# Final residual sum and layer norm: one PSUM bank per chunk, with three chunks summed wholly on the tensor engine

A Trainium2 kernel in raw Bass, reviewed for correctness before it was run.

## The reference

~~~python
import numpy as np
import jax
import jax.numpy as jnp
def _softmax(x, axis=-1):
    return jax.nn.softmax(x, axis=axis)
def _gelu(x):
    return jax.nn.gelu(x, approximate=True)
def _silu(x):
    return jax.nn.silu(x)
def _sigmoid(x):
    return jax.nn.sigmoid(x)
def _layernorm(x, axis=-1, eps=1e-05):
    m = jnp.mean(x, axis=axis, keepdims=True)
    v = jnp.var(x, axis=axis, keepdims=True)
    return (x - m) / jnp.sqrt(v + eps)
def _scatter_add(tgt, idx, src, axis=0):
    return tgt.at[idx].add(src)
def _segment_sum(src, seg, n):
    return jax.ops.segment_sum(src, seg, n)
kernel_name = 'mk_seq_postln_d1_jaxref_r8_c46488'
def setup_inputs(seed: int=0):
    np.random.seed(seed)
    _w = jnp.asarray
    def _L0_attn_setup():
        import jax, jax.numpy as jnp
        import numpy as np
        B, L, D_MODEL, D_STATE, D_HIDDEN = (4, 512, 128, 32, 512)
        RMIN, RMAX, MAX_PHASE = (0.8, 0.95, 2.0 * np.pi)
        def _lru_scan(lam, Bu):
            lam_b = jnp.broadcast_to(lam, Bu.shape)
            def comb(a, b):
                return (a[0] * b[0], b[0] * a[1] + b[1])
            _, states = jax.lax.associative_scan(comb, (lam_b, Bu), axis=1)
            return states
        def _reference_tuple_inner(x3d, nu_log, theta_log, B_re, B_im, C_re, C_im, D_mat, W1, W2, res_logit):
            lam = jnp.exp(-jnp.exp(nu_log) + 1j * jnp.exp(theta_log))
            gamma = jnp.sqrt(1.0 - jnp.abs(lam) ** 2)
            Bn = gamma[:, None] * (B_re + 1j * B_im)
            Bu = jnp.einsum('bld,nd->bln', x3d.astype(jnp.complex64), Bn)
            states = _lru_scan(lam.astype(jnp.complex64), Bu)
            y = jnp.einsum('bln,mn->blm', states, C_re + 1j * C_im).real + jnp.einsum('bld,md->blm', x3d, D_mat)
            z = jax.nn.gelu(y @ W1) @ W2
            out = x3d + jax.nn.sigmoid(res_logit) * z
            st = states[:, -1]
            return (out, st)
        key = jax.random.key(seed)
        ks = jax.random.split(key, 10)
        u1 = jax.random.uniform(ks[0], (D_STATE,))
        u2 = jax.random.uniform(ks[1], (D_STATE,))
        nu_log = jnp.log(-0.5 * jnp.log(u1 * (RMAX ** 2 - RMIN ** 2) + RMIN ** 2))
        theta_log = jnp.log(MAX_PHASE * u2)
        B_re = jax.random.normal(ks[2], (D_STATE, D_MODEL)) / np.sqrt(2.0 * D_MODEL)
        B_im = jax.random.normal(ks[3], (D_STATE, D_MODEL)) / np.sqrt(2.0 * D_MODEL)
        C_re = jax.random.normal(ks[4], (D_MODEL, D_STATE)) / np.sqrt(D_STATE)
        C_im = jax.random.normal(ks[5], (D_MODEL, D_STATE)) / np.sqrt(D_STATE)
        D_mat = jax.random.normal(ks[6], (D_MODEL, D_MODEL)) / np.sqrt(D_MODEL)
        W1 = jax.random.normal(ks[7], (D_MODEL, D_HIDDEN)) * np.sqrt(2.0 / D_MODEL)
        W2 = jax.random.normal(ks[8], (D_HIDDEN, D_MODEL)) * np.sqrt(2.0 / D_HIDDEN)
        res_logit = jnp.asarray(-1.0, dtype=jnp.float32)
        x3d = jax.random.normal(ks[9], (B, L, D_MODEL), dtype=jnp.float32)
        return {'x3d': x3d, 'nu_log': nu_log, 'theta_log': theta_log, 'B_re': B_re, 'B_im': B_im, 'C_re': C_re, 'C_im': C_im, 'D_mat': D_mat, 'W1': W1, 'W2': W2, 'res_logit': res_logit}
    _L0_attn_in = _L0_attn_setup()
    def _L0_ffn_setup():
        import jax, jax.numpy as jnp
        import numpy as np
        TOP_K = 2
        key = jax.random.key(seed)
        ks = jax.random.split(key, 6)
        B, S, D, E, H = (4, 256, 128, 8, 512)
        x = jax.random.normal(ks[0], (B, S, D), dtype=jnp.float32)
        Wg = jax.random.normal(ks[1], (D, E), dtype=jnp.float32) * 0.02
        W1 = jax.random.normal(ks[2], (E, D, H), dtype=jnp.float32) * 0.02
        b1 = jnp.zeros((E, H), dtype=jnp.float32)
        W2 = jax.random.normal(ks[3], (E, H, D), dtype=jnp.float32) * 0.02
        b2 = jnp.zeros((E, D), dtype=jnp.float32)
        return {'x': x, 'Wg': Wg, 'W1': W1, 'b1': b1, 'W2': W2, 'b2': b2}
    _L0_ffn_in = _L0_ffn_setup()
    _d = {'L0_attn_x3d': _L0_attn_in['x3d'], 'L0_attn_nu_log': _L0_attn_in['nu_log'], 'L0_attn_theta_log': _L0_attn_in['theta_log'], 'L0_attn_B_re': _L0_attn_in['B_re'], 'L0_attn_B_im': _L0_attn_in['B_im'], 'L0_attn_C_re': _L0_attn_in['C_re'], 'L0_attn_C_im': _L0_attn_in['C_im'], 'L0_attn_D_mat': _L0_attn_in['D_mat'], 'L0_attn_W1': _L0_attn_in['W1'], 'L0_attn_W2': _L0_attn_in['W2'], 'L0_attn_res_logit': _L0_attn_in['res_logit'], 'L0_ffn_Wg': _L0_ffn_in['Wg'], 'L0_ffn_W1': _L0_ffn_in['W1'], 'L0_ffn_b1': _L0_ffn_in['b1'], 'L0_ffn_W2': _L0_ffn_in['W2'], 'L0_ffn_b2': _L0_ffn_in['b2']}
    _x0 = _d['L0_attn_x3d']
    _d['L0_attn_x3d'] = jax.random.normal(jax.random.fold_in(jax.random.key(seed), 1), (16, 256, 128), dtype=_x0.dtype)
    del _x0
    return _d
def reference(L0_attn_x3d, L0_attn_nu_log, L0_attn_theta_log, L0_attn_B_re, L0_attn_B_im, L0_attn_C_re, L0_attn_C_im, L0_attn_D_mat, L0_attn_W1, L0_attn_W2, L0_attn_res_logit, L0_ffn_Wg, L0_ffn_W1, L0_ffn_b1, L0_ffn_W2, L0_ffn_b2):
    def _L0_attn_ref(x3d, nu_log, theta_log, B_re, B_im, C_re, C_im, D_mat, W1, W2, res_logit):
        import jax, jax.numpy as jnp
        import numpy as np
        B, L, D_MODEL, D_STATE, D_HIDDEN = (4, 512, 128, 32, 512)
        RMIN, RMAX, MAX_PHASE = (0.8, 0.95, 2.0 * np.pi)
        def _lru_scan(lam, Bu):
            lam_b = jnp.broadcast_to(lam, Bu.shape)
            def comb(a, b):
                return (a[0] * b[0], b[0] * a[1] + b[1])
            _, states = jax.lax.associative_scan(comb, (lam_b, Bu), axis=1)
            return states
        def _reference_tuple_inner(x3d, nu_log, theta_log, B_re, B_im, C_re, C_im, D_mat, W1, W2, res_logit):
            lam = jnp.exp(-jnp.exp(nu_log) + 1j * jnp.exp(theta_log))
            gamma = jnp.sqrt(1.0 - jnp.abs(lam) ** 2)
            Bn = gamma[:, None] * (B_re + 1j * B_im)
            Bu = jnp.einsum('bld,nd->bln', x3d.astype(jnp.complex64), Bn)
            states = _lru_scan(lam.astype(jnp.complex64), Bu)
            y = jnp.einsum('bln,mn->blm', states, C_re + 1j * C_im).real + jnp.einsum('bld,md->blm', x3d, D_mat)
            z = jax.nn.gelu(y @ W1) @ W2
            out = x3d + jax.nn.sigmoid(res_logit) * z
            st = states[:, -1]
            return (out, st)
        return _reference_tuple_inner(x3d, nu_log, theta_log, B_re, B_im, C_re, C_im, D_mat, W1, W2, res_logit)[0]
    def _L0_ffn_ref(x, Wg, W1, b1, W2, b2):
        import jax, jax.numpy as jnp
        import numpy as np
        TOP_K = 2
        B, S, D = x.shape
        E = Wg.shape[1]
        xf = x.reshape(-1, D)
        T = xf.shape[0]
        logits = xf @ Wg
        probs = jax.nn.softmax(logits, axis=-1)
        weights, indices = jax.lax.top_k(probs, TOP_K)
        cw = jnp.zeros((T, E), dtype=x.dtype).at[jnp.arange(T)[:, None], indices].set(weights)
        out = jnp.zeros_like(xf)
        for e in range(E):
            h = jax.nn.gelu(xf @ W1[e] + b1[e], approximate=False)
            y = h @ W2[e] + b2[e]
            out = out + y * cw[:, e:e + 1]
        return out.reshape(B, S, D)
    x = L0_attn_x3d
    x = _layernorm(x + _L0_attn_ref(x, L0_attn_nu_log, L0_attn_theta_log, L0_attn_B_re, L0_attn_B_im, L0_attn_C_re, L0_attn_C_im, L0_attn_D_mat, L0_attn_W1, L0_attn_W2, L0_attn_res_logit), axis=-1)
    x = _layernorm(x + _L0_ffn_ref(x, L0_ffn_Wg, L0_ffn_W1, L0_ffn_b1, L0_ffn_W2, L0_ffn_b2), axis=-1)
    return x
_drawn_inputs = setup_inputs
def setup_inputs(seed=0):
    import zlib
    import numpy as np
    out = dict(_drawn_inputs(seed))
    spreads = {'L0_ffn_b1': (0.0, 0.8), 'L0_ffn_b2': (0.0, 0.36)}
    factors = {'L0_ffn_W1': 4.673, 'L0_ffn_W2': 4.239}
    for name, (base, spread) in spreads.items():
        noise = np.random.default_rng([zlib.crc32(name.encode()), seed]).standard_normal(out[name].shape)
        drawn = base * np.exp(spread * noise) if base else spread * noise
        out[name] = jnp.asarray(drawn.astype(out[name].dtype))
    for name, factor in factors.items():
        out[name] = (out[name] * factor).astype(out[name].dtype)
    return out
~~~

## The kernel before

This version passed the check below.

Parts that the change does not touch are left out, as marked.

~~~python
from contextlib import ExitStack
import concourse.bass as bass
from concourse import mybir
P = 128
F32 = mybir.dt.float32
F32R = mybir.dt.float32r
U32 = mybir.dt.uint32
I32 = mybir.dt.int32
ALU = mybir.AluOpType
ACT = mybir.ActivationFunctionType
AX_X = mybir.AxisListType.X
D = 128
NS = 32
H = 512
HB = H // P
E = 8
CHUNK = 512
QT = CHUNK // P
ROW = D + 2
EPS = 1e-5
ROUND = 1.5 * 2.0**23
ROUND15 = 1.5 * 2.0**8
TWO_PI = 6.283185
BIG = 3.0e38
SQ = 3
SLOTS = SQ * P
GC = 2
ROUTE3 = 1
PIECES = (0, 6, 10, 13, 16)
FB = 4
YO = 20
# ... lines 32 to 35 left out
def build(nc, x, nu_log, theta_log, B_re, B_im, C_re, C_im, D_mat, W1, W2, res_logit,
          Wg, FW1, fb1, FW2, fb2, out):
    NSEQ, S, _ = x.shape
    T = NSEQ * S
    NCH = T // CHUNK
    NT = T // P
    NG = NCH // GC
    GT = GC * QT
    pairs = [2 * GT * P * (g + 1) for g in range(NG)]
    MT = (pairs[-1] + E * (SLOTS - 1)) // SLOTS
# ... lines 46 to 48 left out
    PHASES = len(ends)
    begins = [0] + ends[:-1]
    MMAX = max(b - a for a, b in zip(begins, ends))
    LATE = begins[1]
    NSL = MT * SLOTS
    CAP = T + SLOTS
    ZROW = E * CAP
# ... lines 56 to 58 left out
    with ctx:
        def sb(name, shape, dt=F32):
            return ctx.enter_context(nc.sbuf_tensor(name, shape, dt))
        def sem(name):
            return ctx.enter_context(nc.semaphore(name))
        slots_d = nc.dram_tensor("slots_d", [ZROW + SLOTS, ROW], F32, kind="Internal").ap()
        results_d = nc.dram_tensor("results_d", [NSL + 2 * T, D], F32, kind="Internal").ap()
        bank = [ctx.enter_context(nc.psum_tensor(f"bank{i}", [P, 512], F32)) for i in range(8)]
        XT_PS, BU_PS, Y_PS, Z_PS, R_PS, LG_PS = bank[0], bank[1], bank[2], bank[5], bank[6], bank[7]
        H_PS = [bank[3], bank[4]]
        XTB_PS, ZB_PS, YB_PS = bank[0], [bank[1], bank[2]], [bank[5], bank[6]]
# ... lines 70 to 73 left out
        place = sb("place", [P, 2, NT])
        dump = sb("dump", [P, MT * SQ])
        jio = sb("jio", [P, 2, MMAX])
        restart = sb("restart", [P, E * GT])
# ... lines 78 to 129 left out
        nmr = sb("nmr", [P, QT])
        rows = sb("rows", [P, 2, NT, ROW])
        bst = rows[0:E, 0].rearrange("p t r -> p (t r)")[:, 0:H + D]
        lg = sb("lg", [P, NT, E])
        m12 = sb("m12", [P, 2, GT])
# ... lines 135 to 143 left out
        den = sb("den", [P, GT])
        rden = sb("rden", [P, GT])
        cnt = sb("cnt", [P, 2, E])
        filled = sb("filled", [P, NG + 1, E])
        taken = sb("taken", [P, PHASES, E])
        tl = sb("tl", [P, 8, E])
        origin = sb("origin", [P, 2, E + 1])
        at = 2 * n + 2 * GT * (E + 1)
        cmp, cmpd = (early[:, at + i * MMAX * E:at + (i + 1) * MMAX * E].rearrange("p (m e) -> p m e", e=E) for i in range(2))
        ej, rj = sb("ej", [P, MMAX]), sb("rj", [P, MMAX])
        experts = sb("experts", [P, MT], I32)
        first = sb("first", [P, MT], I32)
        tails = sb("tails", [P, E], I32)
        ht_h = [h_h[:, b, 0:SLOTS] for b in range(HB)]
        ht_l = [h_l[:, b, 0:SLOTS] for b in range(HB)]
        xb = late[:, 4 * CHUNK - 2 * SQ * ROW:].rearrange("p (k q r) -> p k q r", k=2, q=SQ)
        xbt_h = [xt_h[:, k, 0:SLOTS] for k in range(2)]
        xbt_l = [xt_l[:, k, 0:SLOTS] for k in range(2)]
        yt = rt
        wslot = sb("wslot", [P, MT * SQ])
        dest = sb("dest", [P, MT * SQ], U32)
        sent = rows[:, 1].rearrange("p t r -> p (t r)")
        def both_results(c):
            home, at = (sent, c) if c < NCH // 2 else (work, c - NCH // 2)
            return home[:, 2 * at * CHUNK:2 * (at + 1) * CHUNK]
        def y01(c):
            return both_results(c).rearrange("p (q k d) -> p k q d", k=2, d=D)
        r3 = late[:, 0:FB * CHUNK].rearrange("p (k q d) -> p k q d", k=FB, q=QT)
        res = fw[:, :, :].rearrange("p e h -> p (e h)")[:, 0:NCH * CHUNK].bitcast(F32).rearrange("p (c q d) -> p c q d", c=NCH, q=QT)
        FQ = FB * QT
        f_st6 = early[:, 0:6 * FQ].rearrange("p (k q n) -> p k q n", k=FB, q=QT)
        f_mv = early[:, 6 * FQ:8 * FQ].rearrange("p (k q n) -> p k q n", k=FB, q=QT)
        f_var, f_nmean, f_rstd, f_nmr = (early[:, n * FQ:(n + 1) * FQ].rearrange("p (k q) -> p k q", k=FB) for n in range(8, 12))
        SUM_PS = [bank[i] for i in (1, 2, 0, 3, 4, 7)]
        names = """zero_ready const_ready par_loaded b_loaded aw_loaded
            exps_ready negnu_ready decay_ready om_ready gam_ready dve_link pool_link ones_ready sig_exp cs_ready
            tables_ready cc_ready setup_t setup_sb w_ready wgm_ready wgc_ready fw_hi fw_lo
            xT_ready xt_sb bu_ready p_ready u_ready q_ready y_ready y_hi y_lo
            pre_a h_act hh_ready hl_ready z_ready r_ready st_ready mv_ready ve_ready rstd_ready nmr_ready
            rt_ready row0_ready row1_ready lg_ready lg_sb
            hits_ready rank_ready rank_sb xin_ready xex_ready routed route_ready
            tails_ready tails_zero prefilled bias_loaded biasT_ready fbias_ready
            xTb_ready meta_ready w1use_ready w2use_ready xb_hi xb_lo preb_ready gelu_b hbh_ready hbh1_ready hbl_ready
            zb_ready yt_ready yT_ready yo_ready
            f_sum f_r f_st f_mv f_ve f_rstd f_nmr f_res f_res_last""".split()
        sm = {n: sem(n) for n in names}
        xr_loaded = [sem(f"xr_loaded{i}") for i in range(2)]
        fst_loaded = [sem(f"fst_loaded{i}") for i in range(2)]
        xb_loaded = [sem(f"xb_loaded{i}") for i in range(2)]
        kept = MT - YO
        GROUP = kept // 3
        assert kept % 3 == 0 and ends[PHASES - 2] <= kept
        dispatched = [sem(f"dispatched{i}") for i in range(NG)]
        returned = [sem(f"returned{i}") for i in range(4)]
        y_loaded = [sem(f"y_loaded{i}") for i in range(NCH)]
        stored = sem("stored")
        NFW = 2 * E
        HSPLIT = HB - 1
        ROUTING = {GC * g + GC + 1: g for g in range(NG - 1)}
        def pieces(c):
            return range(*PIECES[c:c + 2]) if c + 1 < len(PIECES) else range(0)
        def fw_src(n):
            return FW1[n] if n < E else FW2[n - E].rearrange("(c p) d -> p c d", p=P)
        def fw_stage(n):
            return fst[:, n % 2, :]
        def fw_stage_in(n):
            return fst[:, n % 2, :] if n < E else fst[:, n % 2, :].rearrange("p (c d) -> p c d", c=HB)
        def fw_dst(n, part):
            place = 2 * (n // E) + part
            return fw[:, n % E, place * H:(place + 1) * H]
        def wait_loaded(eng, g, k):
            eng.wait_ge(xb_loaded[k], 8 * (g - k) + 16)
        block = ctx.enter_context(nc.Block())
        @block.sync
        def _(sp):
            def over_states(src):
                return bass.AP(tensor=src.tensor, offset=0, ap=[[0, 4], [1, NS], [1, 1]])
            sp.dma_start(logs[:, 0:1], over_states(theta_log)).then_inc(sm["par_loaded"], 16)
            sp.dma_start(logs[:, 1:2], over_states(nu_log)).then_inc(sm["par_loaded"], 16)
            sp.dma_start(logs[:, 2:3], bass.AP(tensor=res_logit.tensor, offset=0, ap=[[0, P], [1, 1]])).then_inc(sm["par_loaded"], 16)
            for k in range(4):
                sp.dma_start(ball[k * NS:(k + 1) * NS, :], B_re if k in (0, 3) else B_im).then_inc(sm["b_loaded"], 16)
            sp.dma_start(xr[:, 0], x_t[0]).then_inc(xr_loaded[0], 16)
            sp.dma_start(cre[:], C_re).then_inc(sm["b_loaded"], 16)
# ... lines 228 to 241 left out
            def zero_rows(row):
                return slots_d[bass.ds(row, SLOTS), :].rearrange("(p q) r -> p (q r)", q=SQ)
            sp.wait_ge(sm["zero_ready"], 1)
            sp.dma_start(zero_rows(ZROW), zeros[:]).then_inc(sm["prefilled"], 16)
# ... lines 246 to 285 left out
            for c in range(NCH):
                sp.wait_ge(sm["f_res"], c + 1)
                if c == NCH - 1:
                    sp.wait_ge(sm["f_res_last"], 1)
                sp.dma_start(out_t[c], res[:, c]).then_inc(stored, 16)
            sp.wait_ge(stored, 16 * NCH)
        @block.gpsimd
        def _(pool):
            pool.memset(ident[:], 0.0).then_inc(sm["pool_link"], 1)
            pool.memset(base_e[:], 2.718281828459045)
            pool.memset(minus[:], -1.0)
            pool.memset(halves[:], 0.5)
            pool.memset(mhalves[:], -0.5).then_inc(sm["pool_link"], 1)
            pool.iota(steps[:], [[1, S]], base=0, channel_multiplier=0, allow_small_or_imprecise_dtypes=True).then_inc(sm["const_ready"], 1)
            pool.wait_ge(sm["par_loaded"], 16 * 3)
            pool.wait_ge(sm["pool_link"], 2)
# ... lines 302 to 344 left out
            def dispatch(g, half):
# ... lines 346 to 348 left out
                for i in range(GT * g + QT * half, GT * g + QT * (half + 1)):
                    for k in range(2):
                        pool.indirect_dma_start(out=slots_d, out_offset=bass.IndirectOffsetOnAxis(ap=slot_i[:, k, i:i + 1], axis=0),
                                                in_=rows[:, k, i, :], in_offset=None).then_inc(dispatched[g], 16)
            def send_back(g):
                pool.wait_ge(sm["yo_ready"], g + 1)
                for q in range(SQ):
                    pool.indirect_dma_start(out=results_d, out_offset=bass.IndirectOffsetOnAxis(ap=dest[:, SQ * g + q:SQ * g + q + 1], axis=0),
# ... lines 357 to 368 left out
            def final_norm(c, k):
                pool.wait_ge(sm["f_mv"], QT * c + QT)
                wait(pool, sm["f_res"], c + 1 - FB)
                pool.tensor_tensor(f_var[:, k], f_mv[:, k, :, 1], epss[:, 4:8], ALU.add).then_inc(sm["f_ve"], 1)
                pool.tensor_tensor(f_nmean[:, k], f_mv[:, k, :, 0], minus[:], ALU.mult)
                pool.wait_ge(sm["f_ve"], c + 1)
                pool.tensor_tensor(f_rstd[:, k], f_var[:, k], mhalves[:], ALU.pow).then_inc(sm["f_rstd"], 1)
                pool.wait_ge(sm["f_rstd"], c + 1)
                pool.tensor_tensor(f_nmr[:, k], f_nmean[:, k], f_rstd[:, k], ALU.mult).then_inc(sm["f_nmr"], 1)
            for c in range(NCH):
                final_norm(c, c % FB)
        @block.scalar
        def _(act):
# ... lines 382 to 385 left out
            def rows_of(c):
                act.wait_ge(sm["nmr_ready"], c + 1)
                for q in range(QT):
                    i = QT * c + q
                    last = act.activation(rows[:, 0, i, 0:D], R_PS[:, q * D:(q + 1) * D], ACT.Identity, bias=nmr[:, q:q + 1], scale=rstd[:, i:i + 1])
                last.then_inc(sm["row0_ready"], 1)
                act.wait_ge(sm["row0_ready"], c + 1)
                act.copy(rows[:, 1, QT * c:QT * (c + 1), 0:D], rows[:, 0, QT * c:QT * (c + 1), 0:D]).then_inc(sm["row1_ready"], 1)
            def y_high(c):
                act.wait_ge(sm["y_ready"], c + 1)
# ... lines 396 to 428 left out
            for a, b, src, sign in ((0, 0, cre, 1.0), (0, 1, cim, -1.0), (1, 0, cim, -1.0), (1, 1, cre, -1.0)):
                places = cc[:, a, :].rearrange("p (r b n) -> p r b n", r=2, b=2)[:, :, b, :]
                act.activation(places, src[:, :].rearrange("p (a n) -> p a n", a=1).to_broadcast([P, 2, NS]),
                               ACT.Copy, scale=sign).then_inc(sm["cc_ready"], 1)
            x_copy(0)
            act.wait_ge(sm["tables_ready"], 1)
            act.activation(cs[:, :, :].rearrange("p a s -> p (a s)"), ph[:, :, :].rearrange("p a s -> p (a s)"),
                           ACT.Sin, scale=TWO_PI).then_inc(sm["cs_ready"], 1)
            x_copy(1)
            act.preload_act_table_set("gelu_apprx_tanh_and_others")
# ... lines 439 to 442 left out
            def evacuate(g, k):
                act.wait_ge(sm["zb_ready"], HB * (g + 1))
                wait(act, sm["yT_ready"], g)
                act.activation(yt[:, 0:SLOTS], ZB_PS[k][:, 0:SLOTS], ACT.Identity,
                               bias=buse[:, k, HB:HB + 1]).then_inc(sm["yt_ready"], 1)
            def step(g, k, now, prev, nxt, far, nth):
                if prev and not now:
                    evacuate(g - 1, 1 - k)
                if now:
                    act.wait_ge(sm["w2use_ready"], g + 1)
                    for b in range(HB):
                        act.wait_ge(sm["preb_ready"], HB * g + (b + 1))
                        wait(act, sm["hbl_ready"], HB * g + (b - 1))
                        act.activation(h32[:, b % 2, 0:SLOTS], H_PS[b % 2][:, 0:SLOTS], ACT.Gelu,
                                       bias=buse[:, k, b:b + 1]).then_inc(sm["gelu_b"], 1)
                        if b % 2 == 0:
                            act.wait_ge(sm["gelu_b"], HB * g + (b + 1))
                            wait(act, sm["zb_ready"], HB * g + (b + 1 - HB))
                            act.copy(ht_h[b], h32[:, b % 2, 0:SLOTS]).then_inc(sm["hbh_ready"], 1)
                        if b == 1 and prev:
                            evacuate(g - 1, 1 - k)
                        if b == 1 and nxt and g + 1 != LATE:
                            x_high(g + 1, 1 - k)
                if prev:
                    act.wait_ge(sm["yT_ready"], g)
                    act.wait_ge(sm["meta_ready"], g)
                    for q in range(SQ):
                        i = (g - 1) * SQ + q
                        w = wslot[:, i:i + 1] if isinstance(i, int) else wslot[:, bass.ds(i, 1)]
                        last = act.activation(row_of_yo(g - 1, q), YB_PS[1 - k][:, q * D:(q + 1) * D], ACT.Copy, scale=w)
                    last.then_inc(sm["yo_ready"], 1)
                if g + 1 == LATE:
                    x_high(g + 1, 1 - k)
            def row_of_yo(g, q):
                if isinstance(g, int):
                    return yo[:, g % YO, q, :]
                return yo[:, bass.ds(g % YO, 1), q, :].rearrange("p a d -> p (a d)")
            def last_rows():
                rows_of(NCH - 1)
                softmax_exp(NG - 1)
                act.preload_act_table_set("gelu_and_others")
            x_high(0, 0)
            rows_of(NCH - 2)
            def sent_back(i):
                return lambda: act.wait_ge(returned[i], 16 * SQ * GROUP)
            walk(act, MT, step, {ROUTE3: lambda: act.wait_ge(sm["rt_ready"], NCH),
                                 ROUTE3 + 1: last_rows,
                                 **{YO + 1 + GROUP * i: sent_back(i) for i in range(3)}})
            def final_apply(c, k):
                act.wait_ge(sm["f_nmr"], c + 1)
                for q in range(QT if c < NCH - 1 else QT // 2):
                    last = act.activation(res[:, c, q, :], r3[:, k, q, :], ACT.Identity, bias=f_nmr[:, k, q:q + 1], scale=f_rstd[:, k, q:q + 1])
                last.then_inc(sm["f_res"], 1)
            for c in range(NCH):
                final_apply(c, c % FB)
        @block.vector
        def _(dve):
            chain = [0]
            def link(ins):
                chain[0] += 1
                ins.then_inc(sm["dve_link"], 1)
                dve.wait_ge(sm["dve_link"], chain[0])
            dve.wait_ge(sm["exps_ready"], 1)
            link(dve.tensor_scalar(turn[:, 0:1], exps[:, 0:1], 0.15915494309189535, None, ALU.mult))
            link(dve.tensor_scalar(turn[:, 1:2], turn[:, 0:1], ROUND, -ROUND, ALU.add, ALU.add))
            link(dve.tensor_tensor(turn[:, 0:1], turn[:, 0:1], turn[:, 1:2], ALU.subtract))
            link(dve.tensor_scalar(turn[:, 2:3], turn[:, 0:1], ROUND15, -ROUND15, ALU.add, ALU.add))
            link(dve.tensor_tensor(turn[:, 3:4], turn[:, 0:1], turn[:, 2:3], ALU.subtract))
            dve.wait_ge(sm["decay_ready"], 1)
            link(dve.tensor_tensor(om[:], decay[:], decay[:], ALU.mult))
            dve.tensor_scalar(om[:], om[:], -1.0, 1.0, ALU.mult, ALU.add).then_inc(sm["om_ready"], 1)
            dve.wait_ge(sm["const_ready"], 1)
            link(dve.tensor_scalar(ph[:, 0, :], steps[:], turn[:, 2:3], None, ALU.mult))
            link(dve.tensor_scalar(ph2[:, 0, :], ph[:, 0, :], ROUND, -ROUND, ALU.add, ALU.add))
            link(dve.tensor_tensor(ph[:, 1, :], ph[:, 0, :], ph2[:, 0, :], ALU.subtract))
            link(dve.scalar_tensor_tensor(out=ph2[:, 1, :], in0=steps[:], scalar=turn[:, 3:4], in1=ph[:, 1, :], op0=ALU.mult, op1=ALU.add))
            link(dve.tensor_scalar(ph2[:, 0, :], ph2[:, 1, :], 0.25, None, ALU.add))
            link(dve.tensor_scalar(cs[:, :, :], ph2[:, :, :], ROUND, -ROUND, ALU.add, ALU.add))
            dve.tensor_tensor(ph[:, :, :], ph2[:, :, :], cs[:, :, :], ALU.subtract).then_inc(sm["tables_ready"], 1)
            link(dve.tensor_scalar(rdec[:, :, :], ph2[:, :, :], 0.0, decay[:, 0:1], ALU.mult, ALU.add))
            link(dve.memset(rdec[:, :, 0:1], 0.0))
            dve.wait_ge(sm["setup_t"], 1)
            dve.tensor_copy(bt[:], Z_PS[:, 0:P])
            dve.tensor_copy(dt[:], Z_PS[:, P:2 * P])
            dve.tensor_copy(wcs[:, :, :].rearrange("p a n -> p (a n)"), Z_PS[:, 2 * P:4 * P]).then_inc(sm["setup_sb"], 1)
# ... lines 528 to 532 left out
            def both(t):
                return t.rearrange("p (a s) -> p a s", a=1).to_broadcast([P, 2, S])
            def two(t):
                return t.rearrange("p (a s) -> p a s", a=2)
            def turn_in(c):
                dve.wait_ge(sm["bu_ready"], c + 1)
# ... lines 539 to 548 left out
            def stats(c):
                dve.wait_ge(sm["rt_ready"], c + 1)
                for q in range(QT):
                    dve.bn_stats(st6[:, q, :], R_PS[:, q * D:(q + 1) * D]).then_inc(sm["st_ready"], 1)
            def aggregate(c):
                dve.wait_ge(sm["st_ready"], QT * (c + 1))
# ... lines 555 to 563 left out
            def chunk(c):
                routing = c in ROUTING
                g = ROUTING.get(c)
                if c + 1 < NCH:
                    turn_back(c + 1, 0)
# ... lines 569 to 578 left out
                hidden_low(c, 2)
                if c >= 1 and not routing:
                    logits(c - 1)
                if routing:
# ... lines 583 to 645 left out
            def route_weights(g):
# ... lines 647 to 650 left out
                dve.tensor_copy(rows[:, 0, t0:t0 + n, D + 1], rden[:])
                dve.tensor_tensor(rows[:, 1, t0:t0 + n, D + 1], xex[:, n * E:n * (E + 1)], rden[:], ALU.mult).then_inc(sm["routed"], 1)
            def route_tiles(n):
                a, b = begins[n], ends[n]
# ... lines 655 to 672 left out
                dve.tensor_scalar(first[:, a:b], rj[:, 0:M], float(ZROW), None, ALU.min).then_inc(sm["route_ready"], 1)
                if not tail:
                    link(dve.tensor_scalar(use, under, -1.0, float(M), ALU.mult, ALU.add))
                    link(dve.scalar_tensor_tensor(out=use, in0=use, scalar=0.0, in1=left, op0=ALU.max, op1=ALU.min))
# ... lines 677 to 695 left out
            dve.wait_ge(sm["const_ready"], 4)
            dve.tensor_copy(rows[:, :, :, D], place[:])
            def expert_of(g):
                return dve.value_load(experts[0:1, g:g + 1], min_val=0, max_val=E - 1)
            def part_of_weights(k, e, a):
                return dve.tensor_copy(wuse[k][:, 2 * a:2 * a + 2, :].rearrange("p a h -> p (a h)"),
                                       fw[:, bass.ds(e, 1), 2 * a * H:2 * (a + 1) * H].rearrange("p a h -> p (a h)"))
            def weights1(g, k, e):
# ... lines 704 to 710 left out
            def meta(g, k):
                i = SQ * g
                cut = (lambda t: t[:, i:i + SQ]) if isinstance(g, int) else (lambda t: t[:, bass.ds(i, SQ)])
                wait_loaded(dve, g, k)
                dve.tensor_tensor(cut(dest), xb[:, k, :, D], cut(dump), ALU.max)
# ... lines 716 to 720 left out
            def step(g, k, now, prev, nxt, far, nth):
                if now:
                    for b in range(HB):
                        if b % 2:
# ... lines 725 to 727 left out
                            dve.wait_ge(sm["hbh1_ready"], 2 * g + (b // 2 + 1))
                        else:
                            dve.wait_ge(sm["hbh_ready"], 2 * g + (b // 2 + 1))
                        dve.tensor_tensor(ht_l[b], h32[:, b % 2, 0:SLOTS], ht_h[b].bitcast(F32), ALU.subtract).then_inc(sm["hbl_ready"], 1)
# ... lines 732 to 740 left out
                            last_weights()
                        if b == 3 and far:
                            weights1(g + 2, k, held[g + 2])
                    if g + 1 == LATE:
                        x_low(g + 1, 1 - k)
                        meta(g + 1, 1 - k)
            for c in range(NCH):
                chunk(c)
                if c == NCH - 2:
                    dve.wait_ge(sm["fw_lo"], NFW)
                    dve.wait_ge(sm["route_ready"], 1)
                    held.extend(expert_of(g) for g in range(2))
                    weights1(0, 0, held[0])
                    weights2(0, 0, held[0])
            logits(NCH - 1)
            route_choice(NG - 1, 0)
            x_low(0, 0)
            weights1(1, 1, held[1])
            meta(0, 0)
            route_choice(NG - 1, 1)
            route_hits(NG - 1)
            def last_ranks():
                stats(NCH - 1)
                aggregate(NCH - 1)
                route_ranks(NG - 1)
                route_tails()
                route_slots(NG - 1)
            def last_weights():
                route_weights(NG - 1)
                route_tiles(PHASES - 1)
                dve.wait_ge(sm["route_ready"], PHASES)
            walk(dve, MT, step, {ROUTE3: last_ranks, ROUTE3 + 1: lambda: route_exponents(NG - 1)})
            def final_sum(c, k):
                wait(dve, sm["f_res"], c + 1 - FB)
                dve.wait_ge(sm["f_sum"], c + 1)
                dve.wait_ge(y_loaded[c], 16)
                dve.tensor_tensor(r3[:, k], SUM_PS[c % len(SUM_PS)][:, :].rearrange("p (q d) -> p q d", q=QT), y01(c)[:, 1], ALU.add).then_inc(sm["f_r"], 1)
            def final_stats(c, k):
                dve.wait_ge(sm["f_r"], c + 1)
                for q in range(QT):
                    dve.bn_stats(f_st6[:, k, q, :], r3[:, k, q, :]).then_inc(sm["f_st"], 1)
            def final_aggregate(c, k):
                wait(dve, sm["f_nmr"], c + 1 - FB)
                dve.wait_ge(sm["f_st"], QT * c + QT)
                for q in range(QT):
                    dve.bn_aggr(f_mv[:, k, q, :], f_st6[:, k, q, :]).then_inc(sm["f_mv"], 1)
            late_from = 4
            for c in range(NCH):
                final_sum(c, c % FB)
                if c > late_from:
                    final_aggregate(c - 1, (c - 1) % FB)
                final_stats(c, c % FB)
                if c < late_from or c == NCH - 1:
                    final_aggregate(c, c % FB)
            c, k = NCH - 1, (NCH - 1) % FB
            dve.wait_ge(sm["f_nmr"], NCH)
            for q in range(QT // 2, QT):
                ins = dve.tensor_scalar(res[:, c, q, :], r3[:, k, q, :], f_rstd[:, k, q:q + 1], f_nmr[:, k, q:q + 1], ALU.mult, ALU.add)
            ins.then_inc(sm["f_res_last"], 1)
        @block.tensor
        def _(pe):
            mm = pe.matmul
            pe.wait_ge(sm["const_ready"], 2)
            def x_transposed(c):
                pe.wait_ge(xr_loaded[c % 2], 16 * (c // 2 + 1))
                wait(pe, sm["xt_sb"], c)
                for q in range(QT):
                    last = pe.transpose(XT_PS[:, q * P:(q + 1) * P], xr[:, c % 2, q, :], ident[:])
                last.then_inc(sm["xT_ready"], 1)
            x_transposed(0)
            pe.wait_ge(sm["b_loaded"], 16 * 7)
            pe.wait_ge(sm["cc_ready"], 4)
            pe.transpose(Z_PS[:, 0:P], ball[:], ident[:])
            pe.transpose(Z_PS[:, P:2 * P], dm[:], ident[:])
            pe.transpose(Z_PS[:, 2 * P:3 * P], cc[:, 0, :], ident[:])
            pe.transpose(Z_PS[:, 3 * P:4 * P], cc[:, 1, :], ident[:]).then_inc(sm["setup_t"], 1)
            def products(out_, wh, wl, xh, xl, start, stop):
                mm(out_, wh, xh, start=start, stop=False)
                mm(out_, wh, xl, start=False, stop=False)
                return mm(out_, wl, xh, start=False, stop=stop)
            def inputs(c):
                pe.wait_ge(sm["xt_sb"], c + 1)
                wait(pe, sm["p_ready"], c)
                mm(BU_PS[:], bt[:], xt32[:, c % 3, :], start=True, stop=True).then_inc(sm["bu_ready"], 1)
            def logits(c):
                pe.wait_ge(sm["r_ready"], c + 1)
# ... lines 827 to 829 left out
                for q in range(QT):
                    last = mm(LG_PS[:, q * E:(q + 1) * E], rt[:, q * P:(q + 1) * P], wgc[:], start=True, stop=True)
                last.then_inc(sm["lg_ready"], 1)
            def r_transposed(c):
                wait(pe, sm["row0_ready"], c)
                for q in range(QT):
                    last = pe.transpose(R_PS[:, q * D:(q + 1) * D], rt[:, q * P:(q + 1) * P], ident[:])
                last.then_inc(sm["rt_ready"], 1)
            def outputs(c):
                wait(pe, sm["y_lo"], c)
                pe.wait_ge(sm["q_ready"], 2 * c + 2)
                mm(Y_PS[:], wcs[:, 0, :], qc, start=True, stop=False)
                mm(Y_PS[:], wcs[:, 1, :], qs, start=False, stop=False)
                mm(Y_PS[:], dt[:], xt32[:, c % 3, :], start=False, stop=True).then_inc(sm["y_ready"], 1)
            def chunk(c):
                pe.wait_ge(sm["y_lo"], c + 1)
                for b in range(HB):
                    wait(pe, sm["h_act"], HB * c + b - 1)
                    products(H_PS[b % 2][:], w1_h[:, b * P:(b + 1) * P], w1_l[:, b * P:(b + 1) * P], y_h[:], y_l[:],
                             True, True).then_inc(sm["pre_a"], 1)
                    if b == 1:
                        if c + 2 < NCH:
# ... lines 852 to 860 left out
                for b in range(HB):
# ... lines 862 to 865 left out
                    if b == HB - 1:
                        pe.wait_ge(sm["h_act"], HB * (c + 1))
                        mm(Z_PS[:], w2_whole, h_whole[:], start=False, stop=True).then_inc(sm["z_ready"], 1)
                        continue
                    pe.wait_ge(sm["hl_ready"], HSPLIT * c + b + 1)
                    products(Z_PS[:], w2_h[:, b * D:(b + 1) * D], w2_l[:, b * D:(b + 1) * D], h_h[:, b, :], h_l[:, b, :],
                             b == 0, False).then_inc(sm["z_ready"], 1)
            def ranks(g):
                pe.wait_ge(sm["const_ready"], 4)
                pe.wait_ge(sm["hits_ready"], g + 1)
                mm(LG_PS[:, 0:E], before[:], cnt[:, 0, :], start=True, stop=True)
                mm(LG_PS[:, E:2 * E], ones[:], cnt[:, 0, :], start=True, stop=True).then_inc(sm["rank_ready"], 1)
            x_transposed(1)
            pe.wait_ge(sm["setup_sb"], 1)
            inputs(0)
            pe.wait_ge(sm["ones_ready"], 1)
            pe.wait_ge(sm["bias_loaded"], 48)
            mm(LG_PS[:, 0:E], ones[:], wg[:], start=True, stop=True).then_inc(sm["wgm_ready"], 1)
            for b in range(HB + 1):
                last = pe.transpose(H_PS[0][:, b * E:(b + 1) * E], bst[:, b * P:(b + 1) * P], ident[0:E, 0:E])
            last.then_inc(sm["biasT_ready"], 1)
            outputs(0)
            inputs(1)
# ... lines 889 to 891 left out
            def xt(g, k):
                wait_loaded(pe, g, k)
                wait(pe, sm["xb_lo"], g)
                for q in range(SQ):
                    last = pe.transpose(XTB_PS[:, q * P:(q + 1) * P], xb[:, k, q, 0:D], ident[:])
                last.then_inc(sm["xTb_ready"], 1)
            def hidden(g, k, b):
                wait(pe, sm["gelu_b"], HB * g + (b - 1))
                products(H_PS[b % 2][:, 0:SLOTS], wuse[k][:, 0, b * P:(b + 1) * P], wuse[k][:, 1, b * P:(b + 1) * P],
                         xbt_h[k], xbt_l[k], True, True).then_inc(sm["preb_ready"], 1)
            def first_hidden(g, k):
                pe.wait_ge(sm["w1use_ready"], g + 1)
# ... lines 904 to 906 left out
            def step(g, k, now, prev, nxt, far, nth):
# ... lines 908 to 910 left out
                if prev:
                    pe.wait_ge(sm["yt_ready"], g)
                    wait(pe, sm["yo_ready"], g - 2)
                    for q in range(SQ):
                        last = pe.transpose(YB_PS[1 - k][:, q * D:(q + 1) * D], yt[:, q * P:(q + 1) * P], ident[:])
                    last.then_inc(sm["yT_ready"], 1)
                if now:
                    pe.wait_ge(sm["w2use_ready"], g + 1)
                    for b in range(HB):
                        if b == 2 and nxt and g + 1 != LATE:
                            first_hidden(g + 1, 1 - k)
                        if b == 3 and far and LATE not in (g + 1, g + 2):
                            xt(g + 2, k)
                        pe.wait_ge(sm["hbl_ready"], HB * g + (b + 1))
                        products(ZB_PS[k][:, 0:SLOTS], wuse[k][:, 2, b * D:(b + 1) * D], wuse[k][:, 3, b * D:(b + 1) * D],
                                 ht_h[b], ht_l[b], b == 0, b == HB - 1).then_inc(sm["zb_ready"], 1)
                    if g + 1 == LATE:
                        xt(g + 1, 1 - k)
                        first_hidden(g + 1, 1 - k)
                        xt(g + 2, k)
            for c in range(NCH):
                chunk(c)
            logits(NCH - 1)
            xt(0, 0)
            pe.wait_ge(sm["w1use_ready"], 1)
            pe.wait_ge(sm["xb_lo"], 1)
            hidden(0, 0, 0)
            hidden(0, 0, 1)
            xt(1, 1)
            r_transposed(NCH - 1)
            def after_last_rows():
                pe.wait_ge(sm["row0_ready"], NCH)
            walk(pe, MT, step, {ROUTE3: lambda: ranks(NG - 1), ROUTE3 + 1: after_last_rows})
            def x1_sum(c):
                wait(pe, sm["f_r"], c + 1 - len(SUM_PS))
                out_ = SUM_PS[c % len(SUM_PS)][:, :].rearrange("p (q d) -> p q d", q=QT)
                mm(out_, ident[:], rows[:, 0, QT * c:QT * (c + 1), 0:D], start=True, stop=False)
            x1_before = {0: [0], 1: [1], 2: [2], 3: [3, 4, 5], 4: [6, 7]}
            for c in range(NCH):
                for n in x1_before.get(c, []):
                    x1_sum(n)
                pe.wait_ge(y_loaded[c], 16)
                mm(SUM_PS[c % len(SUM_PS)][:, :].rearrange("p (q d) -> p q d", q=QT), ident[:], y01(c)[:, 0], start=False, stop=True).then_inc(sm["f_sum"], 1)
def walk(eng, M, step, cuts):
    def one(g):
        if g in cuts:
            cuts[g]()
        step(g, g % 2, g < M, g >= 1, g + 1 < M, g + 2 < M, None)
    for g in range(M + 1):
        one(g)
_INS = ["L0_attn_x3d", "L0_attn_nu_log", "L0_attn_theta_log", "L0_attn_B_re", "L0_attn_B_im", "L0_attn_C_re",
        "L0_attn_C_im", "L0_attn_D_mat", "L0_attn_W1", "L0_attn_W2", "L0_attn_res_logit",
        "L0_ffn_Wg", "L0_ffn_W1", "L0_ffn_b1", "L0_ffn_W2", "L0_ffn_b2"]
_OUTS = [((16, 256, 128), "float32")]
def kernel(**inputs):
    import numpy as _np
    import concourse.bacc as _bacc
    from concourse import mybir as _mybir
    from concourse.bass_utils import run_bass_kernel_spmd as _run
    nc = _bacc.Bacc("TRN2", target_bir_lowering=False, num_devices=1)
    arrays, args = {}, []
    for name in _INS:
        a = _np.ascontiguousarray(inputs[name])
        a = a.reshape(a.shape or (1,))
        arrays[f"in_{name}_dram"] = a
        args.append(nc.dram_tensor(f"in_{name}_dram", a.shape, _mybir.dt.from_np(a.dtype), kind="ExternalInput").ap())
    for i, (shape, dtype) in enumerate(_OUTS):
        dt = _mybir.dt.from_np(_np.dtype(dtype))
        args.append(nc.dram_tensor(f"out_{i}_dram", shape, dt, kind="ExternalOutput").ap())
    build(nc, *args)
    r = _run(nc, [arrays], core_ids=[0])
    return r.results[0]["out_0_dram"]
~~~

## The change

The last phase adds x1 and two expert results per token, then normalises. The change gives each of the eight chunks its own PSUM bank, so the tensor engine can put all x1 terms in place right after the expert walk, without waiting for the vector engine to free banks. For chunks 1, 3 and 5 the second expert result is also added by an identity matmul. The statistics and the final scale then read PSUM directly, which takes three wide additions off the vector engine.

~~~diff
--- before.py
+++ after.py
@@ -173,9 +173,12 @@
         FQ = FB * QT
         f_st6 = early[:, 0:6 * FQ].rearrange("p (k q n) -> p k q n", k=FB, q=QT)
         f_mv = early[:, 6 * FQ:8 * FQ].rearrange("p (k q n) -> p k q n", k=FB, q=QT)
         f_var, f_nmean, f_rstd, f_nmr = (early[:, n * FQ:(n + 1) * FQ].rearrange("p (k q) -> p k q", k=FB) for n in range(8, 12))
-        SUM_PS = [bank[i] for i in (1, 2, 0, 3, 4, 7)]
+        SUM_PS = [bank[i] for i in (7, 0, 3, 4, 1, 2, 5, 6)]
+        ON_PE = (1, 3, 5)
+        def summed(c, q):
+            return SUM_PS[c][:, q * D:(q + 1) * D] if c in ON_PE else r3[:, c % FB, q, :]
         names = """zero_ready const_ready par_loaded b_loaded aw_loaded
             exps_ready negnu_ready decay_ready om_ready gam_ready dve_link pool_link ones_ready sig_exp cs_ready
             tables_ready cc_ready setup_t setup_sb w_ready wgm_ready wgc_ready fw_hi fw_lo
             xT_ready xt_sb bu_ready p_ready u_ready q_ready y_ready y_hi y_lo
@@ -490,9 +493,9 @@
                                  **{YO + 1 + GROUP * i: sent_back(i) for i in range(3)}})
             def final_apply(c, k):
                 act.wait_ge(sm["f_nmr"], c + 1)
                 for q in range(QT if c < NCH - 1 else QT // 2):
-                    last = act.activation(res[:, c, q, :], r3[:, k, q, :], ACT.Identity, bias=f_nmr[:, k, q:q + 1], scale=f_rstd[:, k, q:q + 1])
+                    last = act.activation(res[:, c, q, :], summed(c, q), ACT.Identity, bias=f_nmr[:, k, q:q + 1], scale=f_rstd[:, k, q:q + 1])
                 last.then_inc(sm["f_res"], 1)
             for c in range(NCH):
                 final_apply(c, c % FB)
         @block.vector
@@ -770,16 +773,18 @@
                 route_tiles(PHASES - 1)
                 dve.wait_ge(sm["route_ready"], PHASES)
             walk(dve, MT, step, {ROUTE3: last_ranks, ROUTE3 + 1: lambda: route_exponents(NG - 1)})
             def final_sum(c, k):
+                dve.wait_ge(sm["f_sum"], c + 1)
+                if c in ON_PE:
+                    return
                 wait(dve, sm["f_res"], c + 1 - FB)
-                dve.wait_ge(sm["f_sum"], c + 1)
                 dve.wait_ge(y_loaded[c], 16)
-                dve.tensor_tensor(r3[:, k], SUM_PS[c % len(SUM_PS)][:, :].rearrange("p (q d) -> p q d", q=QT), y01(c)[:, 1], ALU.add).then_inc(sm["f_r"], 1)
+                dve.tensor_tensor(r3[:, k], SUM_PS[c][:, :].rearrange("p (q d) -> p q d", q=QT), y01(c)[:, 1], ALU.add).then_inc(sm["f_r"], 1)
             def final_stats(c, k):
-                dve.wait_ge(sm["f_r"], c + 1)
+                dve.wait_ge(sm["f_r"], c + 1 - sum(n <= c for n in ON_PE))
                 for q in range(QT):
-                    dve.bn_stats(f_st6[:, k, q, :], r3[:, k, q, :]).then_inc(sm["f_st"], 1)
+                    dve.bn_stats(f_st6[:, k, q, :], summed(c, q)).then_inc(sm["f_st"], 1)
             def final_aggregate(c, k):
                 wait(dve, sm["f_nmr"], c + 1 - FB)
                 dve.wait_ge(sm["f_st"], QT * c + QT)
                 for q in range(QT):
@@ -940,18 +945,20 @@
             r_transposed(NCH - 1)
             def after_last_rows():
                 pe.wait_ge(sm["row0_ready"], NCH)
             walk(pe, MT, step, {ROUTE3: lambda: ranks(NG - 1), ROUTE3 + 1: after_last_rows})
-            def x1_sum(c):
-                wait(pe, sm["f_r"], c + 1 - len(SUM_PS))
-                out_ = SUM_PS[c % len(SUM_PS)][:, :].rearrange("p (q d) -> p q d", q=QT)
-                mm(out_, ident[:], rows[:, 0, QT * c:QT * (c + 1), 0:D], start=True, stop=False)
-            x1_before = {0: [0], 1: [1], 2: [2], 3: [3, 4, 5], 4: [6, 7]}
-            for c in range(NCH):
-                for n in x1_before.get(c, []):
-                    x1_sum(n)
+            def add(c, part, start, stop):
+                return mm(SUM_PS[c][:, :].rearrange("p (q d) -> p q d", q=QT), ident[:], part, start=start, stop=stop)
+            for c in range(NCH):
+                if c >= NCH - 2:
+                    pe.wait_ge(sm["yo_ready"], MT + c - NCH + 1)
+                add(c, rows[:, 0, QT * c:QT * (c + 1), 0:D], True, False)
+            for c in range(NCH):
                 pe.wait_ge(y_loaded[c], 16)
-                mm(SUM_PS[c % len(SUM_PS)][:, :].rearrange("p (q d) -> p q d", q=QT), ident[:], y01(c)[:, 0], start=False, stop=True).then_inc(sm["f_sum"], 1)
+                last = add(c, y01(c)[:, 0], False, c not in ON_PE)
+                if c in ON_PE:
+                    last = add(c, y01(c)[:, 1], False, True)
+                last.then_inc(sm["f_sum"], 1)
 def walk(eng, M, step, cuts):
     def one(g):
         if g in cuts:
             cuts[g]()
~~~

## The check

The check is the build for the chip, then a run in the instruction-level simulator with its race detector on. The run must end, and the outputs must be finite and agree with the reference within bounds. The ways it can end:

A. it passes
B. a data race: two accesses to the same memory (SBUF, PSUM or DRAM) that nothing orders, a PSUM bank conflict among them
C. a semaphore race: a wait that different increments can meet, or an increment or clear that is not ordered with a wait and can change what the wait sees
D. deadlock or hang: instructions wait on each other for ever, whether the build finds the cycle, the simulator stops, or the run times out
E. NaN or inf turns up in an output or on the way
F. wrong values: finite, but they differ from the reference by more than the check allows
G. a read of memory that was never written or still holds another tile's data, or an access out of bounds
H. the build refuses the kernel: no space, an operand or instruction that the hardware rules do not allow, or a check of the builder such as low-precision accumulation
I. the chip stops the program with an error

## The review, before the run

Sizes: T = 4096, so NCH = 8, GT = 8 and NG = 4. `pairs[-1]` = 8192, and MT = (8192 + 8·383)//384 = 29. That agrees with `kept % 3 == 0`, since kept = 9. The walk runs steps 0..29, and the last expert tile is 28.

**Banks reused right after the walk.** `SUM_PS` is now banks 7, 0, 3, 4, 1, 2, 5, 6 for chunks 0..7. All eight `start=True` writes are issued before any `y_loaded` wait.
- Bank 7 (LG_PS): last written by `ranks(NG - 1)` at step 1. The vector engine consumes it in `last_ranks`, and later `hbl_ready` waits order that before PE goes on. Safe.
- Bank 0 (XTB_PS): tile 28's hidden products need the high and low parts taken from it. Safe, assuming the elided `first_hidden` lines wait on `xb_lo`, as tile 0 does.
- Banks 3 and 4 (H_PS): the gelu reads lead to `hbl_ready`, which PE waits on through 4·28+4. Safe.
- Banks 1 and 2 (ZB_PS): tile 28 is evacuated from bank 1, and step 29 waits `yt_ready` ≥ 29. Safe.
- Banks 5 and 6 (YB_PS) are new to this phase. Their only guard is `pe.wait_ge(sm["yo_ready"], MT + c - NCH + 1)`.

**Working out banks 5 and 6.** At step g, PE transposes tile g-1 into `YB_PS[1 - k]` with k = g % 2. ACT reads that bank and raises `yo_ready` to g.
- Step 28: k = 0, so `YB_PS[1]` = bank 6, whose read ends with `yo_ready` = 28.
- Step 29: k = 1, so `YB_PS[0]` = bank 5, whose read ends with `yo_ready` = 29.

Chunk 6 uses `SUM_PS[6]` = bank 5 and waits for 29 + 6 - 8 + 1 = 28. Chunk 7 uses bank 6 and waits for 29. The thresholds are paired with the wrong banks for an odd MT.

Chunk 6's matmul may therefore overwrite bank 5 while ACT's three step-29 `act.activation(row_of_yo(g - 1, q), YB_PS[1 - k]...` reads are outstanding. PE has no other wait between its step-29 transposes and this matmul. `yt_ready` ≥ 29 comes from `evacuate`, which precedes those reads. The `yo_ready` wait for 29 comes only with chunk 7, one instruction too late.

This is a write-after-read on the same bytes, and a TensorE write against a ScalarE read in one bank and quadrant. The Trainium skill's PSUM page describes such a collision as a hardware error that is not arbitrated. Six 512-column matmuls come first, so the reads probably finish in time and the values would come out right. A detector that follows ordering would still report it.

**Semaphore counts.** `f_r` now rises for chunks 0, 2, 4, 6, 7. The stats thresholds are 1,1,2,2,3,3,4,5, which match. `f_sum` rises once per chunk, on the last matmul. No wait in the code shown still expects eight `f_r` increments.

**Buffers.**
- `r3`: chunk 4 waits `f_res` ≥ 1 and chunk 6 waits ≥ 3. Chunk 7's slot was never written by chunk 3. Safe.
- `f_st6` slot 1 at chunk 5: the early return skips the `f_res` wait. The `f_r` ≥ 3 wait on the vector engine's own later work puts `final_aggregate(1)` behind it. Safe.
- `f_mv` and the pool outputs keep their `f_nmr` and `f_res` guards.
- PSUM reads for chunks 1, 3, 5: stats wait for `f_sum`. ACT's `summed(c, q)` follows through `f_mv` and `f_nmr`. No bank is written again.
- `y01(c)[:, 1]` on PE comes after `y_loaded[c]` ≥ 16.

**Accumulation.** There is one group per bank: start on x1, stop on the last term. Groups are open together only in different banks. Numerics are still fp32 identity sums.

**Deadlock.** ACT's step 29 needs only work PE issued before the new waits. None found.

Least trusted: the `yo_ready` threshold for chunk 6 against the 5, 6 order in `SUM_PS`.

A 0.12, B 0.80, C 0.02, D 0.01, E 0.01, F 0.02, G 0.01, H 0.01, I 0.00

Forecast: B.

## The result

The version failed with a data race.

~~~text
PsumBankConflict: PSUM bank conflict (core 0): Activation READ(bank5) and the earlier PE WRITE(bank5) both use PSUM bank 5, partitions 0-31, and nothing orders them: the earlier instruction is PE instruction #1199 and engine Activation is only synchronized with PE instructions through #1192. Two engines may not access one 2048-byte PSUM bank within the same 32-partition quadrant at the same time, reads included and whether or not their bytes overlap (here partitions 0-127 on PE and 0-127 on Activation): the bank is one single-ported RAM per partition and the hardware does not arbitrate. On trn2 the NEFF runs to completion and NRT reports TRAINIUM_NC_ERROR_TYPE_PSUM_COLLISION (NRT_EXEC_COMPLETED_WITH_ERR, code 1004), a colliding read can return corrupted data and a colliding Activation or DVE write is mostly dropped; measured for every pairing of a PE write, an Activation read or write and a DVE read or write in one block, clean across quadrants and across banks. Order the two with a semaphore wait, or put them on different banks. (neuron-cc's scheduler fences such pairs, in a pass concourse does not run; Tile serializes the accesses to each PSUM bank.)
Prior Instruction I-6693 :  PE Matmult wait:S[yo_ready]>=28 out=[dt.float32@bank5_set:[[512, 128], [1, 512]]] in=[dt.float32@rows_set+3120:[[8320, 128], [130, 4], [1, 128]], dt.float32@ident_set:[[128, 128], [1, 128]]] start_tensor_calc=True stop_tensor_calc=False tile_size=(128, 128) tile_position=(0, 0) 
Current Instruction I-2593 : ACT Activation wait:S[meta_ready]>=29 out=[dt.float32@work_set+3072:[[7680, 128], [1, 128]]] in=[dt.float32@bank5_set:[[512, 128], [1, 128]], 0, dt.float32@wslot_set+84:[[87, 128], [1, 1]], 0] func=ActivationFunctionType.Copy 
~~~

## The repair

A later version passed the same check. Against the failing version:

~~~diff
--- before.py
+++ after.py
@@ -168,19 +168,19 @@
             return home[:, 2 * at * CHUNK:2 * (at + 1) * CHUNK]
         def y01(c):
             return both_results(c).rearrange("p (q k d) -> p k q d", k=2, d=D)
         r3 = late[:, 0:FB * CHUNK].rearrange("p (k q d) -> p k q d", k=FB, q=QT)
         res = fw[:, :, :].rearrange("p e h -> p (e h)")[:, 0:NCH * CHUNK].bitcast(F32).rearrange("p (c q d) -> p c q d", c=NCH, q=QT)
         FQ = FB * QT
         f_st6 = early[:, 0:6 * FQ].rearrange("p (k q n) -> p k q n", k=FB, q=QT)
         f_mv = early[:, 6 * FQ:8 * FQ].rearrange("p (k q n) -> p k q n", k=FB, q=QT)
         f_var, f_nmean, f_rstd, f_nmr = (early[:, n * FQ:(n + 1) * FQ].rearrange("p (k q) -> p k q", k=FB) for n in range(8, 12))
-        SUM_PS = [bank[i] for i in (7, 0, 3, 4, 1, 2, 5, 6)]
+        SUM_PS = [bank[i] for i in (7, 0, 3, 4, 1, 2, 6, 5)]
         ON_PE = (1, 3, 5)
         def summed(c, q):
             return SUM_PS[c][:, q * D:(q + 1) * D] if c in ON_PE else r3[:, c % FB, q, :]
         names = """zero_ready const_ready par_loaded b_loaded aw_loaded
             exps_ready negnu_ready decay_ready om_ready gam_ready dve_link pool_link ones_ready sig_exp cs_ready
             tables_ready cc_ready setup_t setup_sb w_ready wgm_ready wgc_ready fw_hi fw_lo
             xT_ready xt_sb bu_ready p_ready u_ready q_ready y_ready y_hi y_lo
             pre_a h_act hh_ready hl_ready z_ready r_ready st_ready mv_ready ve_ready rstd_ready nmr_ready
             rt_ready row0_ready row1_ready lg_ready lg_sb
~~~

## Why

**The fault.** Two lines disagree about which bank ACT finishes with last: `SUM_PS = [bank[i] for i in (7, 0, 3, 4, 1, 2, 5, 6)]` and `pe.wait_ge(sm["yo_ready"], MT + c - NCH + 1)`. The first gives bank 5 to chunk 6 and bank 6 to chunk 7. The second makes chunk 6 wait for 28 and chunk 7 for 29.

**Which tile uses which bank.** MT is 29; the tool's `wslot_set` row of 87 elements is MT·SQ with SQ = 3. `YB_PS` is `[bank[5], bank[6]]`, and step g uses `YB_PS[1 - k]` with k = g % 2.

- Step 28: k = 0, so bank 6. ACT's last read there raises `yo_ready` to 28.
- Step 29: k = 1, so bank 5. ACT's last read there raises `yo_ready` to 29.

Chunk 6 therefore waits for the reads of bank 6 and then writes bank 5.

**Order of events.** In step 29 PE transposes tile 28 into bank 5 and raises `yT_ready` to 29. PE then issues the x1 matmuls of chunks 0 to 5, which need no wait. The matmul of chunk 6 needs only `yo_ready` ≥ 28, which step 28 supplies. ACT meanwhile waits for `yT_ready` and `meta_ready` and reads bank 5 three times. Only after the third read does `yo_ready` reach 29, and PE's first wait for 29 is chunk 7's.

**The message fits this.**

- The PE input `rows_set+3120` is 24·130, row tile 24 = QT·6, so it is chunk 6. Its wait is `S[yo_ready]>=28`.
- The ACT scale `wslot_set+84` is 28·3, so it is the first read of step 29. Its wait is `S[meta_ready]>=29`.
- #1199 is the seventh PE instruction after #1192. That fits #1192 as the last transpose of step 29, which ACT waits for, followed by the x1 matmuls of chunks 0 to 6.

**The repair.** Its single changed line swaps the last two entries to `(7, 0, 3, 4, 1, 2, 6, 5)`. Chunk 6 now writes bank 6 after `yo_ready` ≥ 28, and chunk 7 writes bank 5 after `yo_ready` ≥ 29. Each wait now covers the last ACT reads of the bank it protects.

This is a cure: the order comes from a real semaphore edge from the reader to the writer, and no check is relaxed. The matmuls, the addition in `final_sum` and `summed` all index the same table, so they move together. Chunks 6 and 7 are not in `ON_PE`, so the swap does not change which chunks are read from PSUM by `final_apply`.

Keeping the old table and waiting for 29 at both chunks would also order the accesses (not run).

**What stays open.** The pairing depends on the parity of MT: with an even MT the last tile would use bank 6 and the old order would fit (not run). The message names the PE write as the earlier access. It does not show whether the two overlapped in time, nor whether values were damaged, because the run stopped there.

## On a chip

Yes, it could do harm: the Trainium skill's PSUM page says a TensorE write and a ScalarE read in the same bank and quadrant at once raise `PSUM_COLLISION`, and that colliding reads mostly return wrong data. By the code, a read that comes after the `start=True` matmul would also take chunk 6's x1 for the output of tile 28. How often the two would meet on a chip is not shown.

## The review in hindsight

The review found the fault and the letter. The deciding step was working out `1 - k` for steps 28 and 29 and setting the two banks beside the thresholds 28 and 29. It did not accept that a wait on the right semaphore must guard the right bank. It also looked for any other edge, and rejected `yt_ready` because `evacuate` comes before the reads.

One sentence is weak: "so the reads probably finish in time and the values would come out right." That was a guess about timing: it counts six matmuls but gives no time for them or for the reads. The tool lists the PE write as the earlier access and the ACT read as the current one, so the run gives that guess no support. The related phrase "write-after-read" describes the intended order, while the report has the write first.

## What to carry to other kernels

When PSUM banks that alternate between tiles are handed to a later phase, work out from the real trip count which bank the last tile uses, and pair each wait threshold with the reads of that very bank. A threshold computed from the loop's end and a bank list written by hand can each look right and still be crossed by parity. Check also for a wait that sits one instruction too late: a later instruction's wait does not protect an earlier write on the same engine.
